# A change to a kernel

A Trainium2 kernel in Tile for eight cores. Each change is traced through the code before it is run; then its result is given, and at the end why.

## The inputs

From the reference program:

~~~python
kernel_name = 'mk_hybrid_d1_jaxref_r8_b96e72'
~~~

The reference program's inputs, by name, type and shape, before any split over the cores:

~~~text
L0_attn_a_input_data: bfloat16 [16, 256, 128]
L0_attn_a_qk: bfloat16 [128, 128]
L0_attn_a_ov: bfloat16 [128, 128]
L0_attn_b_ln1_g: bfloat16 [128]
L0_attn_b_ln1_b: bfloat16 [128]
L0_attn_b_w_in: bfloat16 [128, 512]
L0_attn_b_w_conv: bfloat16 [256, 4]
L0_attn_b_b_conv: bfloat16 [256]
L0_attn_b_w_xproj: bfloat16 [256, 96]
L0_attn_b_w_dt: bfloat16 [64, 256]
L0_attn_b_b_dt: bfloat16 [256]
L0_attn_b_A_log: bfloat16 [256, 16]
L0_attn_b_Dp: bfloat16 [256]
L0_attn_b_w_out: bfloat16 [256, 128]
L0_attn_b_ln2_g: bfloat16 [128]
L0_attn_b_ln2_b: bfloat16 [128]
L0_attn_b_w_ff1: bfloat16 [128, 512]
L0_attn_b_b_ff1: bfloat16 [512]
L0_attn_b_w_ff2: bfloat16 [512, 128]
L0_attn_b_b_ff2: bfloat16 [128]
L0_ffn_Wg: bfloat16 [128, 8]
L0_ffn_W1: bfloat16 [8, 128, 256]
L0_ffn_W2: bfloat16 [8, 256, 128]
~~~

## The kernel

This version passes the check below.

~~~python
import numpy as np
from concourse import mybir
import concourse.bass as bass
AF = mybir.ActivationFunctionType
ALU = mybir.AluOpType
AX = mybir.AxisListType
BF = mybir.dt.bfloat16
F16 = mybir.dt.float16
F32 = mybir.dt.float32
GROUPS = [list(range(8))]
EPS = 1e-5
NIT = 6
CAP = 512.0
def input_shard_spec():
    return {"L0_attn_a_input_data": (("core_a", "core_b", "hbm"), None, None)}
def const_table():
    cols = []
    i = np.arange(128)
    j = i // 8
    oneh = (j[:, None] == np.arange(16)[None, :]).astype(np.float32)
    oneh = np.concatenate([oneh, np.full((128, 1), 2.0 ** 14, np.float32)], axis=1)
    thr0 = (2.0 ** -(16.0 - j))[:, None]
    tmul = ((j + 1.0) / 17.0)[:, None]
    delta = np.array([2.0 ** -16] + [2.0 ** -(17.0 - k) for k in range(1, 16)])
    delta = np.broadcast_to(delta[None, :], (128, 16))
    c17 = np.broadcast_to((17.0 ** -np.arange(NIT))[None, :], (128, NIT))
    deltaw = np.concatenate([delta, np.full((128, 1), 2.0 ** -16)], axis=1)
    deltaw[:, 0] = 0.0
    for a in (oneh, thr0, tmul, delta, c17, deltaw):
        cols.append(np.asarray(a, np.float32))
    return np.ascontiguousarray(np.concatenate(cols, axis=1))
def kernel(tc, ins, outs):
    nc = tc.nc
    I = {k.replace("L0_", ""): v for k, v in ins.items()}
    x_in, out = I["attn_a_input_data"], outs[0]
    B = lambda k: I["attn_b_" + k]
    with (
        tc.sbuf_pool(name="w", bufs=1) as W,
        tc.sbuf_pool(name="s", bufs=1) as S,
        tc.sbuf_pool(name="r", bufs=2) as R,
    ):
        ps = {}
        def mm(shape, dt=F32, tag="mm"):
            pool, bufs = ps["pool"], ps["bufs"]
            return pool.tile(shape, dt, name=tag, tag=tag, bufs=bufs[tag])
        def big(shape, dt=F32):
            return mm(shape, dt, "big")
        V, A, G, T = nc.vector, nc.scalar, nc.gpsimd, nc.tensor
        x0 = S.tile([128, 4, 128], BF, name="x0")
        for b in range(2):
            (nc.sync if b == 0 else nc.scalar).dma_start(out=x0[:, 2 * b:2 * b + 2, :].rearrange("p k d -> p (k d)"), in_=x_in[b].rearrange("(p k) d -> p (k d)", k=2))
        qk = W.tile([128, 128], BF, name="qk")
        ov = W.tile([128, 128], BF, name="ov")
        wg = W.tile([128, 8], BF, name="wg")
        nc.sync.dma_start(out=qk[:], in_=I["attn_a_qk"][:, :])
        nc.sync.dma_start(out=ov[:], in_=I["attn_a_ov"][:, :])
        nc.sync.dma_start(out=wg[:], in_=I["ffn_Wg"][:, :])
        tab = const_table()
        NT = tab.shape[1]
        ct = W.tile([128, NT], F32, name="ct")
        ctab = nc.inline_tensor(tab, name="ctab")
        nc.sync.dma_start(out=ct[:], in_=ctab[:, :])
        w1 = W.tile([128, 8, 256], BF, name="w1")
        w2 = W.tile([128, 8, 2, 128], BF, name="w2")
        for e in range(0, 8, 2):
            nc.sync.dma_start(out=w1[:, e:e + 2, :], in_=I["ffn_W1"][e:e + 2].rearrange("e d f -> d e f"))
            nc.sync.dma_start(out=w2[:, e:e + 2], in_=I["ffn_W2"][e:e + 2].rearrange("e (c f) d -> f e c d", c=2))
        win = W.tile([128, 512], BF, name="win")
        nc.sync.dma_start(out=win[:], in_=B("w_in")[:, :])
        wcb = W.tile([128, 256, 4], BF, name="wcb")
        nc.sync.dma_start(out=wcb[:].rearrange("p a b -> p (a b)"), in_=B("w_conv").rearrange("a b -> (a b)").partition_broadcast(128))
        wxp = W.tile([128, 2, 96], BF, name="wxp")
        nc.sync.dma_start(out=wxp[:], in_=B("w_xproj").rearrange("(c d) n -> d c n", c=2))
        wdt = W.tile([64, 256], BF, name="wdt")
        nc.sync.dma_start(out=wdt[:], in_=B("w_dt")[:, :])
        wout = W.tile([128, 2, 128], BF, name="wout")
        nc.sync.dma_start(out=wout[:], in_=B("w_out").rearrange("(c d) n -> d c n", c=2))
        wf1 = W.tile([128, 512], BF, name="wf1")
        nc.sync.dma_start(out=wf1[:], in_=B("w_ff1")[:, :])
        wf2 = W.tile([128, 4, 128], BF, name="wf2")
        nc.sync.dma_start(out=wf2[:], in_=B("w_ff2").rearrange("(c d) n -> d c n", c=4))
        alog = W.tile([128, 2, 16], BF, name="alog")
        nc.sync.dma_start(out=alog[:], in_=B("A_log").rearrange("(c d) n -> d c n", c=2))
        rows = W.tile([14, 128], BF, name="rows")
        r0 = 0
        for nm, c in (("ln1_g", 1), ("ln1_b", 1), ("ln2_g", 1), ("ln2_b", 1), ("b_conv", 2), ("b_dt", 2), ("Dp", 2), ("b_ff1", 4)):
            nc.sync.dma_start(out=rows[r0:r0 + c, :], in_=B(nm).rearrange("(c d) -> c d", c=c))
            r0 += c
        bf2b = W.tile([128, 128], BF, name="bf2b")
        nc.sync.dma_start(out=bf2b[:], in_=B("b_ff2")[:].partition_broadcast(128))
        oneh = ct[:, 0:17]
        thr0 = ct[:, 17:18]
        tmul = ct[:, 18:19]
        delta = ct[:, 19:35]
        c17 = ct[:, 35:35 + NIT]
        deltaw = ct[:, 35 + NIT:52 + NIT]
        id16 = W.tile([128, 128], F16, name="id16")
        idb = W.tile([128, 128], BF, name="idb")
        ident_t = W.tile([128, 128], F32, name="ident")
        ident = ident_t[:]
        maskb = W.tile([128, 3, 128], BF, name="maskb")
        mhalf = W.tile([128, 8], F32, name="mhalf")
        cmat = W.tile([128, 128], F32, name="cmat")
        idrep = W.tile([128, 128, 8], F16, name="idrep")
        wgc = W.tile([128, 8], F32, name="wgc")
        man0 = tc.manual_schedule(engines={mybir.EngineType.PE, mybir.EngineType.Activation, mybir.EngineType.DVE, mybir.EngineType.Pool})
        man0.__enter__()
        G.memset(mhalf[:], -0.5)
        wz = W.tile([128, 512], F16, name="wz")
        V.memset(wz[:], 0.0)
        def warm(t, n, cols=512):
            for _ in range(n):
                T.matmul(t[:, 0:cols], wz[:, 0:128], wz[:, 0:cols], start=True, stop=True)
        def iden(t):
            G.memset(t[:], 0.0)
            G.affine_select(out=t[:], in_=t[:], pattern=[[-1, 128]], compare_op=ALU.not_equal, fill=1.0, base=0, channel_multiplier=1)
        iden(id16)
        wg32 = W.tile([128, 8], F32, name="wg32")
        iden(idb)
        G.memset(maskb[:], 0.0)
        for i, base in enumerate((0, -1, 0)):
            G.affine_select(out=maskb[:, i, :], in_=maskb[:, i, :], pattern=[[-1, 128]], compare_op=ALU.is_ge, fill=-1e30, base=base, channel_multiplier=1)
        def consts():
            iden(ident_t)
            G.tensor_copy(out=wg32[:], in_=wg[:])
            G.tensor_scalar(out=cmat[:], in0=ident, scalar1=-1.0 / 128.0, scalar2=1.0, op0=ALU.add, op1=ALU.mult)
            G.tensor_copy(out=idrep[:], in_=id16[:, :, None].to_broadcast([128, 128, 8]))
        def consts2():
            wgp = mm([128, 8])
            T.matmul(wgp[:], cmat[:], wg32[:], start=True, stop=True)
            V.tensor_copy(out=wgc[:], in_=wgp[:])
        junk1 = W.tile([1, 8], F32, name="junk1")
        def preload(f, after):
            A.activation(junk1[0:1, 0:1], after, f)
        def rstd(var_ap, n, name, scale=1.0, eps=EPS):
            ve = R.tile([128, n], F32, name=name + "v", tag=name + "v")
            V.tensor_scalar(out=ve[:], in0=var_ap, scalar1=scale, scalar2=eps, op0=ALU.mult, op1=ALU.add)
            rs = R.tile([128, n], F32, name=name + "r", tag=name + "r")
            G.tensor_tensor(out=rs[:], in0=ve[:], in1=mhalf[:, 0:n], op=ALU.pow)
            return rs
        def stats(xt, name):
            st = R.tile([128, 2, 6], F32, name=name + "s", tag=name + "s")
            mv = R.tile([128, 2, 2], F32, name=name + "m", tag=name + "m")
            for k in range(2):
                V.bn_stats(out=st[:, k, :], in_=xt[:, k, :])
            for k in range(2):
                V.bn_aggr(out=mv[:, k, :], in_=st[:, k, :])
            return mv
        x1 = S.tile([128, 4, 128], F32, name="x1")
        SC = 1.0 / float(np.sqrt(128.0))
        def attn(pw, WARM):
            bs = range(2)
            xb = [x0[:, 2 * b:2 * b + 2, :] for b in bs]
            h, hT, qT, hvs, sc, P, ri, PT, tp, mvs, rss = ([None, None] for _ in range(11))
            for b in bs:
                mvs[b] = stats(xb[b], "la")
                rss[b] = rstd(mvs[b][:, :, 1], 2, "la")
            consts()
            for b in bs:
                h[b] = R.tile([128, 2, 128], F16, name="h", tag="h")
                tp[b] = mm([128, 256], F16)
                for k in range(2):
                    V.tensor_scalar(out=h[b][:, k, :], in0=xb[b][:, k, :], scalar1=mvs[b][:, k, 0:1], scalar2=rss[b][:, k:k + 1], op0=ALU.subtract, op1=ALU.mult)
                    T.transpose(tp[b][:, k * 128:(k + 1) * 128], h[b][:, k, :], id16[:])
                hT[b] = R.tile([128, 256], F16, name="hT", tag="hT")
                if b == 0:
                    A.copy(hT[b][:], tp[b][:])
                else:
                    V.tensor_copy(out=hT[b][:], in_=tp[b][:])
            warm(pw, WARM["b"])
            for b in bs:
                qp = mm([128, 256])
                T.matmul(qp[:], qk[:], hT[b][:], start=True, stop=True)
                qT[b] = R.tile([128, 256], F16, name="qT", tag="qT")
                V.tensor_copy(out=qT[b][:], in_=qp[:])
            for b in bs:
                hv = mm([128, 2, 128])
                for k in range(2):
                    T.matmul(hv[:, k, :], hT[b][:, k * 128:(k + 1) * 128], ov[:], start=True, stop=True)
                hvs[b] = R.tile([128, 2, 128], F16, name="hvs", tag="hvs")
                A.copy(hvs[b][:], hv[:])
                sc[b] = mm([128, 2, 256])
                for k in range(2):
                    T.matmul(sc[b][:, k, :], qT[b][:, k * 128:(k + 1) * 128], hT[b][:], start=True, stop=False)
                    T.matmul(sc[b][:, k, :], idb[:], (maskb[:, 0:2, :] if k == 0 else maskb[:, 0:3:2, :]), start=False, stop=True)
            sms = []
            for b in bs:
                mx = R.tile([128, 2], F32, name="mx", tag="mx")
                nmx = R.tile([128, 2], F32, name="nmx", tag="nmx")
                sm = R.tile([128, 2], F32, name="sm", tag="sm")
                sms.append(sm)
                P[b] = R.tile([128, 2, 256], F16, name="P", tag="P")
                V.reduce_max(mx[:], sc[b][:], axis=AX.X)
                G.tensor_scalar(out=nmx[:], in0=mx[:], scalar1=-SC, scalar2=1.0, op0=ALU.mult, op1=ALU.mult)
                for k in range(2):
                    A.activation(P[b][:, k, :], sc[b][:, k, :], AF.Exp, bias=nmx[:, k:k + 1], scale=SC, accum_out=sm[:, k:k + 1])
            prep_wj()
            consts2()
            warm(pw, WARM["c"])
            PT, o = {}, {}
            def pt_(b, k):
                PT[b, k] = R.tile([128, 2, 128], F16, name="PT", tag="PT", bufs=4)
                pt = mm([128, 2, 128], F16)
                for j in range(2):
                    T.transpose(pt[:, j, :], P[b][:, k, j * 128:(j + 1) * 128], id16[:])
                V.tensor_copy(out=PT[b, k][:], in_=pt[:])
            def o_(b, k):
                o[b, k] = mm([128, 128])
                for j in range(2):
                    T.matmul(o[b, k][:], PT[b, k][:, j, :], hvs[b][:, j, :], start=(j == 0), stop=(j == 1))
            def x1_(b, k):
                V.scalar_tensor_tensor(out=x1[:, 2 * b + k, :], in0=o[b, k][:], scalar=ri[b][:, k:k + 1], in1=xb[b][:, k, :], op0=ALU.mult, op1=ALU.add)
            def ri_(b):
                ri[b] = R.tile([128, 2], F32, name="ri", tag="ri")
                V.reciprocal(ri[b][:], sms[b][:])
            pt_(0, 0)
            warm(pw, 1)
            pt_(0, 1)
            warm(pw, 1)
            o_(0, 0)
            pt_(1, 0)
            warm(pw, 1)
            ri_(0)
            x1_(0, 0)
            o_(0, 1)
            pt_(1, 1)
            warm(pw, 1)
            x1_(0, 1)
            o_(1, 0)
            o_(1, 1)
            ri_(1)
            x1_(1, 0)
            x1_(1, 1)
        def moe_tiles(tag):
            d = {}
            d["p"] = S.tile([128, 4, 8], F32, name="p" + tag)
            d["snd"] = S.tile([128, 512], F32, name="snd" + tag, tag="snd")
            d["rcv"] = S.tile([128, 512], F32, name="rcv" + tag, tag="rcv")
            d["thr"] = S.tile([128, 8, 1], F32, name="thr" + tag)
            d["y"] = S.tile([128, 4, 8, 128], F16, name="y", tag="ymoe")
            for b in range(2):
                d["hT", b] = S.tile([128, 256], F16, name="hT%d%s" % (b, tag))
            d["dense"] = moe_dense(d, {2: 2} if tag == "1" else {}, tag == "1")
            d["grp"] = [[0], [1]]
            return d
        def gate_t(b, xt, d, nw=0):
            xb = xt[:, 2 * b:2 * b + 2, :]
            tp = mm([128, 256])
            warm(tp, nw, 256)
            for k in range(2):
                T.transpose(tp[:, k * 128:(k + 1) * 128], xb[:, k, :], ident)
            d["tp", b] = tp
        def gate_c(b, d, eng):
            xT = R.tile([128, 256], F32, name="xT", tag="xT")
            if eng is A:
                A.copy(xT[:], d["tp", b][:])
            else:
                eng.tensor_copy(out=xT[:], in_=d["tp", b][:])
            d["xT", b] = xT
        def gate_s(b, xt, d, agg=True):
            n = 2 * len(d["grp"][b])
            if b == d["grp"][b][0]:
                d["mv", b] = R.tile([128, n, 2], F32, name="gmv%d" % n, tag="gmv%d" % n)
            else:
                d["mv", b] = d["mv", d["grp"][b][0]]
            d["st", b] = R.tile([128, 2, 6], F32, name="gst", tag="gst")
            for k in range(2):
                V.bn_stats(out=d["st", b][:, k, :], in_=xt[:, 2 * b + k, :])
            if agg:
                gate_g(b, d)
        def gate_g(b, d):
            o = 2 * b - 2 * d["grp"][b][0]
            for k in range(2):
                V.bn_aggr(out=d["mv", b][:, o + k, :], in_=d["st", b][:, k, :])
        def gate_l(b, d):
            b0 = d["grp"][b][0]
            if b == b0:
                d["lg", b] = mm([128, 2 * len(d["grp"][b]), 8], tag=ps["lg"])
            for k in range(2):
                T.matmul(d["lg", b0][:, 2 * (b - b0) + k, :], d["xT", b][:, k * 128:(k + 1) * 128], wgc[:], start=True, stop=True)
        def gate_r(bs, d):
            n = 2 * len(bs)
            d["rs", bs[0]] = R.tile([128, n], F32, name="grs%d" % n, tag="grs%d" % n)
            ve = R.tile([128, n], F32, name="gve%d" % n, tag="gve%d" % n)
            V.tensor_scalar(out=ve[:], in0=d["mv", bs[0]][:, :, 1], scalar1=1.0, scalar2=EPS, op0=ALU.mult, op1=ALU.add)
            G.tensor_tensor(out=d["rs", bs[0]][:], in0=ve[:], in1=mhalf[:, 0:n], op=ALU.pow)
        def gate_m(bs, d):
            b0, n = bs[0], 2 * len(bs)
            lm = R.tile([128, n], F32, name="lmx%d" % n, tag="lmx%d" % n)
            V.reduce_max(lm[:], d["lg", b0][:], axis=AX.X)
            l2 = R.tile([128, n, 8], F32, name="l2%d" % n, tag="l2%d" % n)
            d["l2", b0] = l2
            V.tensor_tensor(out=l2[:], in0=d["lg", b0][:], in1=lm[:, :, None].to_broadcast([128, n, 8]), op=ALU.subtract)
        def gate_e(bs, d):
            b0, n = bs[0], 2 * len(bs)
            l2, rs = d["l2", b0], d["rs", b0]
            V.tensor_tensor(out=l2[:], in0=l2[:], in1=rs[:, :, None].to_broadcast([128, n, 8]), op=ALU.mult)
            d["ex", b0] = R.tile([128, n, 8], F32, name="ex%d" % n, tag="ex%d" % n)
            A.activation(d["ex", b0][:], l2[:], AF.Exp)
        def gate_x(bs, d):
            b0, n = bs[0], 2 * len(bs)
            d["sx", b0] = R.tile([128, n], F32, name="sx%d" % n, tag="sx%d" % n)
            V.reduce_sum(d["sx", b0][:], d["ex", b0][:], axis=AX.X)
        def gate_i(bs, d):
            b0, n = bs[0], 2 * len(bs)
            d["rx", b0] = R.tile([128, n], F32, name="rx%d" % n, tag="rx%d" % n)
            V.reciprocal(d["rx", b0][:], d["sx", b0][:])
        def gate_p(bs, d):
            b0, n = bs[0], 2 * len(bs)
            ex, rx = d["ex", b0], d["rx", b0]
            for b in bs:
                o = 2 * (b - b0)
                pr = R.tile([128, 2, 16, 8], F32, name="pr", tag="pr")
                V.tensor_tensor(out=pr[:], in0=ex[:, o:o + 2, None, :].to_broadcast([128, 2, 16, 8]), in1=rx[:, o:o + 2, None, None].to_broadcast([128, 2, 16, 8]), op=ALU.mult)
                d["pr", b] = pr
        def gate_w(b, d, n):
            if ("rp", b) not in d:
                d["rp", b] = mm([128, 256], tag=ps["rp"])
            warm(d["rp", b], n, 256)
        def gate_n(b, d):
            gate_w(b, d, 0)
            rp = d["rp", b]
            for k in range(2):
                T.transpose(rp[:, k * 128:(k + 1) * 128], d["pr", b][:, k].rearrange("p a b -> p (a b)"), ident)
            V.tensor_copy(out=d["snd"][:, b * 256:(b + 1) * 256], in_=rp[:])
        def gate_q(bs, d):
            b0, n = bs[0], 2 * len(bs)
            V.tensor_tensor(out=d["p"][:, 2 * b0:2 * b0 + n, :], in0=d["ex", b0][:], in1=d["rx", b0][:, :, None].to_broadcast([128, n, 8]), op=ALU.mult)
        def gate_nb(bs, d):
            b0, n = bs[0], 2 * len(bs)
            d["nb", b0] = R.tile([128, n], F32, name="gnb%d" % n, tag="gnb%d" % n)
            V.scalar_tensor_tensor(out=d["nb", b0][:], in0=d["mv", b0][:, :, 0], scalar=-1.0, in1=d["rs", b0][:], op0=ALU.mult, op1=ALU.mult)
        def gate_h(b, xt, d, eng, ks=(0, 1)):
            b0 = d["grp"][b][0]
            mv, rs = d["mv", b0], d["rs", b0]
            if ks[0] == 0:
                d["h", b] = R.tile([128, 2, 128], F16, name="hm", tag="hm")
            h = d["h", b]
            for k in ks:
                o = 2 * (b - b0) + k
                if eng is A:
                    A.activation(h[:, k, :], xt[:, 2 * b + k, :], AF.Identity, bias=d["nb", b0][:, o:o + 1], scale=rs[:, o:o + 1])
                else:
                    eng.tensor_scalar(out=h[:, k, :], in0=xt[:, 2 * b + k, :], scalar1=mv[:, o, 0:1], scalar2=rs[:, o:o + 1], op0=ALU.subtract, op1=ALU.mult)
        def gate_hT(b, d):
            d["hps", b] = mm([128, 256], F16)
            for k in range(2):
                T.transpose(d["hps", b][:, k * 128:(k + 1) * 128], d["h", b][:, k, :], id16[:])
        def gate_hc(b, d, eng):
            if eng is A:
                A.copy(d["hT", b][:], d["hps", b][:])
            else:
                eng.tensor_copy(out=d["hT", b][:], in_=d["hps", b][:])
        def moe_dense(d, nw, early):
            seq = [(b, e) for b in range(2) for e in range(8)]
            hps, hgs = {}, {}
            def up(i):
                b, e = seq[i]
                wide = ps["hp"] == "big"
                if not wide or i % 2 == 0:
                    hps[i] = mm([128, 2, 256], tag=ps["hp"]) if not wide else big([128, 4, 256])
                hp = hps[i][:] if not wide else hps[i - i % 2][:, 2 * (i % 2):2 * (i % 2) + 2, :]
                for f in range(2):
                    T.matmul(hp[:, f, :], w1[:, e, f * 128:(f + 1) * 128], d["hT", b][:], start=True, stop=True)
                hps[i, 0] = hp
            def gelu(i):
                hgs[i] = R.tile([128, 2, 256], F16, name="hg", tag="hg", bufs=4)
                A.activation(hgs[i][:], hps[i, 0], AF.Gelu)
            def down(i, yp):
                b, e = seq[i]
                for k in range(2):
                    for i2 in range(2):
                        for f in range(2):
                            T.matmul(yp[:, k, i2, :], hgs[i + i2][:, f, k * 128:(k + 1) * 128], w2[:, e + i2, f, :], start=(f == 0), stop=(f == 1))
            def copy(p, yp):
                b, e = seq[2 * p]
                A.copy(d["y"][:, 2 * b:2 * b + 2, e:e + 2, :], yp[:])
            for i in range(2):
                up(i)
            gelu(0)
            gelu(1)
            up(2)
            up(3)
            yield 0
            for p in range(1, 9):
                if p < 8:
                    gelu(2 * p)
                    gelu(2 * p + 1)
                if p == 1 and early:
                    up(4)
                    up(5)
                yp = mm([128, 2, 2, 128])
                warm(yp[:].rearrange("p a b c -> p (a b c)"), nw.get(p, 0))
                down(2 * p - 2, yp)
                if 1 < p < 7:
                    up(2 * p + 2)
                    up(2 * p + 3)
                if p < 8:
                    yield p
                if p == 1 and not early:
                    up(4)
                    up(5)
                copy(p - 1, yp)
            warm(mm([128, 512]) if ps["hp"] == "mm" else big([128, 512]), 4)
        def exchange(dst, src, **pat):
            with tc.collective(replica_groups=GROUPS, shared_outs=[dst], sems=1) as cc:
                inc = cc.remote_dma_broadcast_einops(dst, src, remote_sem=cc.sems[0], **pat)
                cc.wait_inc(cc.sems[0], inc, acquire=[dst])
        def moe_core(d, tag, hook=None):
            exchange(d["rcv"][:], d["snd"][:], rearrange="R (j S) f -> S (j R) f")
            dense = d["dense"]
            lo = S.tile([128, 1], F32, name="lo" + tag)
            thr = S.tile([128, 1], F32, name="th" + tag)
            w = S.tile([128, 1], F32, name="w" + tag)
            WT = S.tile([128, NIT], F32, name="wt" + tag)
            TW = S.tile([128, NIT], F32, name="tw" + tag)
            UT = S.tile([128, NIT, 17], F32, name="ut" + tag)
            UL = S.tile([128, NIT, 17], F32, name="ul" + tag)
            junk = S.tile([128, 512], BF, name="jk" + tag, tag="jk")
            thr = [thr0] + [S.tile([128, 1], F32, name="th%d%s" % (i, tag))[:] for i in range(1, NIT)]
            with tc.manual_schedule(engines={mybir.EngineType.DVE, mybir.EngineType.PE, mybir.EngineType.Activation}):
                if hook:
                    hook[0]()
                for it in range(NIT):
                    next(dense)
                    cnt = R.tile([128, 1], F32, name="cnt", tag="cnt")
                    V.tensor_scalar(out=junk[:], in0=d["rcv"][:], scalar1=thr[it], scalar2=2.0 ** -4, op0=ALU.is_ge, op1=ALU.add, accum_out=cnt[:])
                    if it == 1:
                        V.tensor_scalar(out=TW[:, 1:NIT], in0=c17[:, 0:NIT - 1], scalar1=w[:], scalar2=tmul, op0=ALU.mult, op1=ALU.mult)
                        V.tensor_copy(out=UT[:, :, 0:16], in_=WT[:, :, None].to_broadcast([128, NIT, 16]))
                    if it >= 2:
                        g = R.tile([128, 17], F32, name="g2", tag="g2")
                        V.scalar_tensor_tensor(out=g[:], in0=cps[:], scalar=CAP, in1=UL[:, it - 1, :], op0=ALU.is_ge, op1=ALU.mult, accum_out=lo[:])
                    if it == 2 and hook:
                        hook[2]()
                    if it >= 1:
                        if it == NIT - 1:
                            V.tensor_copy(out=UT[:, it, 16:17], in_=lo[:])
                        else:
                            V.tensor_copy(out=UL[:, it, 0:16], in_=WT[:, it:it + 1].to_broadcast([128, 16]))
                            V.tensor_tensor(out=UT[:, it, 16:17], in0=lo[:], in1=TW[:, it + 1:it + 2], op=ALU.add)
                            V.tensor_copy(out=UL[:, it, 16:17], in_=lo[:])
                    cp = mm([128, 17], tag=ps["cp"])
                    T.matmul(cp[:], cnt[:].to_broadcast([128, 128]), oneh, start=True, stop=True)
                    g = R.tile([128, 17], F32, name="g", tag="g")
                    if it == 1 and hook:
                        hook[1]()
                    if it == 0:
                        V.scalar_tensor_tensor(out=g[:, 0:16], in0=cp[:, 0:16], scalar=CAP, in1=delta, op0=ALU.is_ge, op1=ALU.mult, accum_out=lo[:])
                        gw_ = R.tile([128, 17], F32, name="gw", tag="gw")
                        V.scalar_tensor_tensor(out=gw_[:], in0=cp[:], scalar=CAP, in1=deltaw, op0=ALU.is_ge, op1=ALU.mult, accum_out=w[:])
                        V.scalar_tensor_tensor(out=thr[1], in0=w[:], scalar=tmul, in1=lo[:], op0=ALU.mult, op1=ALU.add)
                        V.tensor_scalar(out=WT[:], in0=c17, scalar1=w[:], scalar2=None, op0=ALU.mult)
                    else:
                        cps = cp
                        V.scalar_tensor_tensor(out=g[:], in0=cp[:], scalar=CAP, in1=UT[:, it, :], op0=ALU.is_ge, op1=ALU.mult, accum_out=(thr[it + 1] if it < NIT - 1 else lo[:]))
                for _ in dense:
                    pass
            exchange(d["thr"][:], lo[:], repeat="R p f -> S p R f")
        def moe_combine(d, tag, sink):
            p = d["p"]
            sel = S.tile([128, 4, 8], F32, name="sel" + tag)
            th = d["thr"].rearrange("p r f -> p (r f)")[:, None, :].to_broadcast([128, 4, 8])
            V.tensor_tensor(out=sel[:], in0=p[:], in1=th, op=ALU.is_ge)
            q = S.tile([128, 4, 8], F32, name="q" + tag)
            V.scalar_tensor_tensor(out=q[:], in0=sel[:], scalar=2.0 ** -120, in1=p[:], op0=ALU.max, op1=ALU.mult)
            M = S.tile([128, 4], F32, name="M" + tag)
            V.reduce_max(M[:], q[:], axis=AX.X)
            gt = S.tile([128, 4, 8], F16, name="gt" + tag)
            V.tensor_tensor(out=q[:], in0=q[:], in1=M[:, :, None].to_broadcast([128, 4, 8]), op=ALU.is_equal)
            V.tensor_tensor(out=gt[:], in0=q[:], in1=p[:], op=ALU.mult)
            dga = S.tile([128, 4, 128, 8], F16, name="dga" + tag, tag="db")
            gt32 = S.tile([128, 4, 8], F32, name="gt32" + tag)
            V.tensor_tensor(out=gt32[:], in0=q[:], in1=p[:], op=ALU.mult)
            def diag(a, lo_, hi_, eng):
                if eng is A:
                    for e in range(lo_, hi_):
                        A.mul(dga[:, a, :, e], id16[:], gt32[:, a, e:e + 1])
                else:
                    eng.tensor_tensor(out=dga[:, a, :, lo_:hi_], in0=idrep[:, :, lo_:hi_], in1=gt[:, a, None, lo_:hi_].to_broadcast([128, 128, hi_ - lo_]), op=ALU.mult)
            cms = []
            diag(2, 3, 6, G)
            diag(3, 0, 3, G)
            diag(0, 0, 4, V)
            diag(0, 4, 8, V)
            diag(1, 0, 8, V)
            diag(2, 0, 3, V)
            diag(2, 6, 8, A)
            diag(3, 3, 8, A)
            for a in range(4):
                cm = mm([128, 128])
                cms.append(cm)
                for e in range(8):
                    T.matmul(cm[:], dga[:, a, :, e], d["y"][:, a, e, :], start=(e == 0), stop=(e == 7))
                if a >= 1:
                    sink(a - 1, cms[a - 1])
            sink(3, cms[3])
        vecs = W.tile([128, 14], F32, name="vecs")
        wj = W.tile([128, 4, 256], F16, name="wj")
        nA = W.tile([128, 2, 16], F32, name="nA")
        bfp = W.tile([128, 4], F32, name="bfp")
        wf1g = W.tile([128, 512], F16, name="wf1g")
        b2c = W.tile([128, 1], BF, name="b2c")
        dDp = W.tile([128, 2, 128], F16, name="dDp")
        def prep_wj():
            for j in range(4):
                G.tensor_tensor(out=wj[:, j, :], in0=win[:, 0:256], in1=wcb[:, :, j], op=ALU.mult)
            A.activation(nA[:], alog[:], AF.Exp)
        def prep_a():
            vp = mm([128, 14])
            T.matmul(vp[:], rows[:], idb[0:14, 0:14], start=True, stop=True)
            V.tensor_copy(out=vecs[:], in_=vp[:])
            V.tensor_copy(out=b2c[:], in_=vecs[:, 3:4])
        bps = []
        def prep_c():
            V.tensor_tensor(out=bfp[:], in0=vecs[:, 10:14], in1=bps[0][:], op=ALU.add)
        def prep_b():
            G.tensor_scalar(out=nA[:], in0=nA[:], scalar1=-1.0, scalar2=1.0, op0=ALU.mult, op1=ALU.mult)
            bp_ = mm([128, 4])
            for c in range(4):
                T.matmul(bp_[:, c:c + 1], wf1[:, c * 128:(c + 1) * 128], b2c[:], start=True, stop=True)
            bps.append(bp_)
            G.tensor_scalar(out=wf1g[:], in0=wf1[:], scalar1=vecs[:, 2:3], scalar2=1.0, op0=ALU.mult, op1=ALU.mult)
            for c in range(2):
                G.tensor_scalar(out=dDp[:, c, :], in0=id16[:], scalar1=vecs[:, 8 + c:9 + c], scalar2=1.0, op0=ALU.mult, op1=ALU.mult)
        g1, b1, g2, b2 = (vecs[:, i:i + 1] for i in range(4))
        WARM = {"a": 9, "b": 1, "c": 2, "ln1": 6, "scan": 1, "tail1": 2, "tail2": 2}
        p1 = tc.tile_pool(name="ps1", bufs=1, space=bass.MemoryType.PSUM)
        ps["pool"] = p1.__enter__()
        ps["bufs"] = {"mm": 6, "cp": 2}
        ps["hp"] = "mm"
        ps["cp"] = "cp"
        ps["lg"] = "mm"
        ps["rp"] = "mm"
        d1 = moe_tiles("1")
        pw = mm([128, 512], tag="cp")
        warm(pw, WARM["a"])
        attn(pw, WARM)
        for b in range(2):
            gate_t(b, x1, d1)
            gate_c(b, d1, A)
        for b in range(2):
            gate_s(b, x1, d1)
            gate_r([b], d1)
        gate_h(0, x1, d1, G)
        gate_h(1, x1, d1, G)
        gate_l(0, d1)
        gate_l(1, d1)
        gate_w(0, d1, 13)
        gate_m([0], d1)
        gate_e([0], d1)
        gate_m([1], d1)
        gate_e([1], d1)
        preload(AF.Gelu, d1["ex", 1][0:1, 0, 0:1])
        for f in (gate_x, gate_i, gate_p):
            f([0], d1)
            f([1], d1)
        gate_n(0, d1)
        gate_hT(0, d1)
        gate_hc(0, d1, A)
        gate_n(1, d1)
        next(d1["dense"])
        gate_hT(1, d1)
        gate_q([0], d1)
        gate_q([1], d1)
        gate_hc(1, d1, A)
        man0.__exit__(None, None, None)
        moe_core(d1, "1", (prep_a, prep_b, prep_c))
        x2 = S.tile([128, 4, 128], F32, name="x2")
        mv1, rts, sts = [], [], []
        def sink1(a, cm):
            if a % 2 == 0:
                sts.append(R.tile([128, 2, 6], F32, name="st1", tag="st1"))
            st = sts[a // 2]
            V.tensor_tensor(out=x2[:, a, :], in0=x1[:, a, :], in1=cm[:], op=ALU.add)
            V.bn_stats(out=st[:, a % 2, :], in_=x2[:, a, :])
            if a == 1:
                fin1(0)
        def fin1(b):
            mv = R.tile([128, 2, 2], F32, name="mv1", tag="mv1")
            for k in range(2):
                V.bn_aggr(out=mv[:, k, :], in_=sts[b][:, k, :])
            mv1.append(mv)
            rts.append(rstd(mv[:, :, 1], 2, "l1t", scale=1.0 + EPS, eps=EPS * EPS))
        tT = S.tile([128, 2, 259], F16, name="tT")
        G.memset(tT[:, :, 0:3], 0.0)
        ET = mybir.EngineType
        man = tc.manual_schedule(engines={ET.PE, ET.Activation, ET.DVE, ET.Pool})
        man.__enter__()
        moe_combine(d1, "1", sink1)
        preload(AF.Silu, d1["y"][0:1, 3, 7, 0:1])
        p1.__exit__(None, None, None)
        p2 = tc.tile_pool(name="ps2", bufs=1, space=bass.MemoryType.PSUM, reuse_waits="tile")
        ps["pool"] = p2.__enter__()
        ps["bufs"] = {"big": 2, "yp": 2, "mm": 2}
        ps["hp"] = "big"
        ps["cp"] = "yp"
        ps["lg"] = "yp"
        ps["rp"] = "yp"
        u = S.tile([128, 4, 128], F32, name="u")
        zs = S.tile([128, 2, 512], F16, name="zs")
        xm = S.tile([128, 2, 512], F16, name="xm")
        dl = S.tile([128, 2, 512], F32, name="dl")
        us = {(c, b): S.tile([128, 256], F16, name="us%d%d" % (c, b)) for c in range(2) for b in range(2)}
        uT = {(c, b): S.tile([128, 2, 128], F16, name="uT%d%d" % (c, b)) for c in range(2) for b in range(2)}
        bt = S.tile([128, 4, 16], F32, name="bt")
        db = S.tile([128, 4, 16, 128], F16, name="db", tag="db")
        cb = S.tile([128, 16, 512], F16, name="cb", tag="cb")
        dx = S.tile([96, 512], F16, name="dx")
        yz = S.tile([128, 2, 512], F16, name="yz")
        x3 = S.tile([128, 4, 128], F32, name="x3")
        cscr = nc.dram_tensor("cscr", [16, 512], F16)
        d2 = moe_tiles("2")
        x2b = S.tile([128, 4, 128], F32, name="x2b")
        pw = mm([128, 512], tag="yp")
        xp = [big([128, 512]) for c in range(2)]
        zp = [None, None]
        def norm1(b):
            n = R.tile([128, 2, 128], F16, name="n1", tag="n1")
            tp = mm([128, 2, 128], F16)
            for k in range(2):
                V.tensor_scalar(out=n[:, k, :], in0=x2[:, 2 * b + k, :], scalar1=mv1[b][:, k, 0:1], scalar2=rts[b][:, k:k + 1], op0=ALU.subtract, op1=ALU.mult)
                T.transpose(tp[:, k, :], n[:, k, :], id16[:])
                if k == 0:
                    warm(pw, 1, 256)
            A.activation(tT[:, b, 3:259].rearrange("q (p k) -> q k p", k=2), tp[:], AF.Identity, bias=b1, scale=g1)
        def zproj(b):
            zp[b] = mm([128, 2, 256], tag="yp" if b else "mm")
            for c in range(2):
                T.matmul(zp[b][:, c, :], win[:, 256 + c * 128:384 + c * 128], tT[:, b, 3:259], start=True, stop=True)
        def inproj(b, c):
            for j in range(4):
                T.matmul(xp[c][:, b * 256:(b + 1) * 256], wj[:, j, c * 128:(c + 1) * 128], tT[:, b, j:j + 256], start=(j == 0), stop=(j == 3))
        def zsilu(b):
            A.activation(zs[:, :, b * 256:(b + 1) * 256], zp[b][:], AF.Silu)
        warm(pw, 4)
        fin1(1)
        norm1(0)
        warm(pw, 2)
        zproj(0)
        inproj(0, 0)
        zsilu(0)
        norm1(1)
        inproj(0, 1)
        zproj(1)
        inproj(1, 0)
        inproj(1, 1)
        zsilu(1)
        ru, nb = [], []
        for b in range(2):
            ru.append(rstd(mv1[b][:, :, 1], 2, "l1u"))
            nb.append(R.tile([128, 2], F32, name="nb", tag="nb"))
            V.scalar_tensor_tensor(out=nb[b][:], in0=mv1[b][:, :, 0], scalar=-1.0, in1=ru[b][:], op0=ALU.mult, op1=ALU.mult)
        dp = mm([96, 512])
        bp = mm([128, 4, 16])
        for c in range(2):
            A.activation(xm[:, c, :], xp[c][:], AF.Silu, bias=vecs[:, 4 + c:5 + c])
            T.matmul(dp[:], wxp[:, c, :], xm[:, c, :], start=(c == 0), stop=(c == 1))
        preload(AF.Softplus, xm[0:1, 1, 0:1])
        V.tensor_copy(out=dx[:], in_=dp[:])
        nc.sync.dma_start(out=cscr[:, :], in_=dx[80:96, :])
        warm(pw, 2)
        for a in range(4):
            for c in range(2):
                T.matmul(bp[:, a, :], xm[:, c, a * 128:(a + 1) * 128], wxp[:, c, 64:80], start=(c == 0), stop=(c == 1))
        V.tensor_copy(out=bt[:], in_=bp[:])
        for b in range(2):
            nc.sync.dma_start(out=cb[:, 0:4, b * 256:(b + 1) * 256], in_=cscr[0:4, b * 256:(b + 1) * 256].partition_broadcast(128))
        for q in range(1, 4):
            nc.sync.dma_start(out=cb[:, 4 * q:4 * q + 4, :], in_=cscr[4 * q:4 * q + 4, :].partition_broadcast(128))
        for c in range(2):
            lp = big([128, 512])
            T.matmul(lp[:], wdt[:, c * 128:(c + 1) * 128], dx[0:64, :], start=True, stop=True)
            A.activation(dl[:, c, :], lp[:], AF.Softplus, bias=vecs[:, 6 + c:7 + c])
        def diag_b(eng, a, q):
            eng.tensor_tensor(out=db[:, a, 4 * q:4 * q + 4, :], in0=id16[:, None, :].to_broadcast([128, 4, 128]), in1=bt[:, a, 4 * q:4 * q + 4, None].to_broadcast([128, 4, 128]), op=ALU.mult)
        def b4(t, c):
            return t[:, c, :].rearrange("p (b t) -> p b t", b=2)
        def us_dl(eng, c):
            for b in range(2):
                sl = slice(b * 256, b * 256 + 256)
                eng.tensor_tensor(out=us[c, b][:], in0=dl[:, c, sl], in1=xm[:, c, sl], op=ALU.mult)
                eng.memset(dl[:, c, b * 256:b * 256 + 1], 1.0e30)
        def uT_c(c):
            if c == 0:
                ups = [mm([128, 2, 128], F16)[:] for b in range(2)]
            else:
                t = mm([128, 4, 128], F16)
                ups = [t[:, 0:2], t[:, 2:4]]
            for b in range(2):
                for k in range(2):
                    T.transpose(ups[b][:, k, :], us[c, b][:, k * 128:(k + 1) * 128], id16[:])
                if c == 0:
                    V.tensor_copy(out=uT[c, b][:], in_=ups[b])
            for b in range(2 * c):
                A.copy(uT[c, b][:], ups[b])
        diag_b(V, 0, 0)
        diag_b(V, 1, 0)
        us_dl(V, 0)
        uT_c(0)
        diag_b(G, 2, 0)
        diag_b(G, 3, 0)
        for a in range(4):
            diag_b(G, a, 1)
        us_dl(G, 1)
        for a in range(4):
            diag_b(G, a, 2)
        groups = [(c, q, b) for c in range(2) for q in range(4) for b in range(2)]
        ats, bpt, hct, ypt = {}, {}, {}, {}
        def exps(c, q):
            t = R.tile([128, 2, 4, 256], F32, name="at", tag="at", bufs=4)
            ats[c, q] = t
            dv = b4(dl, c)
            if (c, q) == (0, 0):
                for b in range(2):
                    for n in range(4):
                        A.activation(t[:, b, n, :], dv[:, b, :], AF.Exp, scale=nA[:, c, 4 * q + n:4 * q + n + 1])
            else:
                for n in range(4):
                    A.activation(t[:, :, n, :], dv, AF.Exp, scale=nA[:, c, 4 * q + n:4 * q + n + 1])
        def bps(g):
            c, q, b = groups[g]
            if g == 0:
                bpt[g] = [mm([128, 2, 256], tag="yp")[:] for n2 in range(2)]
            else:
                t = big([128, 4, 256])
                bpt[g] = [t[:, 0:2], t[:, 2:4], t]
            for n2 in range(2):
                for k in range(2):
                    T.matmul(bpt[g][n2][:, :, k * 128:(k + 1) * 128], uT[c, b][:, k, :], db[:, 2 * b + k, 4 * q + 2 * n2:4 * q + 2 * n2 + 2, :], start=True, stop=True)
        def scan(g):
            c, q, b = groups[g]
            hs = R.tile([128, 4, 256], F16, name="hs", tag="hs", bufs=4)
            for n0, n1 in ([(i, i + 1) for i in range(4)] if g == 0 else [(0, 4)]):
                src = bpt[g][n0 // 2][:, n0 % 2, :] if g == 0 else bpt[g][2][:].rearrange("p a b -> p (a b)")
                V.tensor_tensor_scan(out=hs[:, n0:n1].rearrange("p a b -> p (a b)"), data0=ats[c, q][:, b, n0:n1].rearrange("p a b -> p (a b)"), data1=src, initial=0.0, op0=ALU.mult, op1=ALU.add)
            if g == 15:
                yzm(1, 0)
            hc = R.tile([128, 4, 256], F16, name="hc", tag="hc", bufs=4)
            hct[g] = hc
            eng = V if g < 2 or g >= 14 else G
            for n0, n1 in ([(0, 2), (2, 4)] if g == 15 else [(0, 4)]):
                eng.tensor_tensor(out=hc[:, n0:n1], in0=hs[:, n0:n1], in1=cb[:, 4 * q + n0:4 * q + n1, b * 256:(b + 1) * 256], op=ALU.mult)
        def yacc(g):
            c, q, b = groups[g]
            if q == 0:
                ypt[c, b] = mm([128, 256], tag="yp")
                T.matmul(ypt[c, b][:], dDp[:, c, :], xm[:, c, b * 256:(b + 1) * 256], start=True, stop=False)
            yv = ypt[c, b][:]
            for n in range(4):
                T.matmul(yv, id16[:], hct[g][:, n, :], start=False, stop=(q == 3 and n == 3))
        def yzm(c, b):
            V.tensor_tensor(out=yz[:, c, b * 256:(b + 1) * 256], in0=ypt[c, b][:], in1=zs[:, c, b * 256:(b + 1) * 256], op=ALU.mult)
        for i in range(3):
            exps(0, i)
        bps(0)
        bps(1)
        pw2 = mm([128, 512])
        for g in range(16):
            if g % 2 == 0 and 3 <= g // 2 + 2 < 8:
                exps((g // 2 + 2) // 4, (g // 2 + 2) % 4)
            scan(g)
            if g == 0:
                for a in range(4):
                    for n in range(12, 16):
                        A.mul(db[:, a, n, :], id16[:], bt[:, a, n:n + 1])
            if g == 3:
                uT_c(1)
            if g + 2 < 16:
                bps(g + 2)
            if g == 14:
                yacc(13)
                yacc(14)
                warm(pw2, 3)
                continue
            if g == 15:
                continue
            if 2 <= g < 14:
                warm(pw2, 4 if g == 13 else WARM["scan"])
            if g == 9:
                yzm(0, 0)
                yzm(0, 1)
            if g >= 1:
                yacc(g - 1)
            if g == 12:
                G.tensor_tensor(out=x2b[:], in0=x2[:], in1=bf2b[:, None, :].to_broadcast([128, 4, 128]), op=ALU.add)
            if g == 5:
                for a in range(4):
                    A.activation(u[:, a, :], x2[:, a, :], AF.Identity, bias=nb[a // 2][:, a % 2:a % 2 + 1], scale=ru[a // 2][:, a % 2:a % 2 + 1])
        preload(AF.Gelu_apprx_tanh, ats[1, 3][0:1, 0, 3, 0:1])
        mo4 = [mm([128, 2, 128]) for b in range(2)]
        u2, xs, mv2, hn, fgs, fos = ([None, None] for _ in range(6))
        def outp(b):
            for k in range(2):
                for c in range(2):
                    T.matmul(mo4[b][:, k, :], yz[:, c, b * 256:(b + 1) * 256].rearrange("p (t k) -> p k t", k=2)[:, k, :], wout[:, c, :], start=(c == 0), stop=(c == 1))
        sts2 = {}
        def ln2_u(b):
            u2[b] = R.tile([128, 2, 128], F32, name="u2", tag="u2")
            V.tensor_tensor(out=u2[b][:], in0=u[:, 2 * b:2 * b + 2, :], in1=mo4[b][:], op=ALU.add)
        def ln2_s(b):
            sts2[b] = R.tile([128, 2, 6], F32, name="st2", tag="st2")
            for k in range(2):
                V.bn_stats(out=sts2[b][:, k, :], in_=u2[b][:, k, :])
        def ln2_a(b):
            mv = R.tile([128, 2, 2], F32, name="mv2", tag="mv2")
            for k in range(2):
                V.bn_aggr(out=mv[:, k, :], in_=sts2[b][:, k, :])
            mv2[b] = (mv, rstd(mv[:, :, 1], 2, "l2"))
            xs[b] = R.tile([128, 2, 128], F32, name="xs", tag="xs")
            G.tensor_tensor(out=xs[b][:], in0=x2b[:, 2 * b:2 * b + 2, :], in1=u2[b][:], op=ALU.add)
        n2s = {}
        def ln2_b(b, k):
            mv, rs = mv2[b]
            if k == 0:
                n2s[b] = (R.tile([128, 2, 128], F16, name="n2", tag="n2"), mm([128, 256], F16, tag="yp"))
            n, tp = n2s[b]
            V.tensor_scalar(out=n[:, k, :], in0=u2[b][:, k, :], scalar1=mv[:, k, 0:1], scalar2=rs[:, k:k + 1], op0=ALU.subtract, op1=ALU.mult)
            T.transpose(tp[:, k * 128:(k + 1) * 128], n[:, k, :], id16[:])
            if k == 1:
                hn[b] = R.tile([128, 256], F16, name="h2T", tag="h2T")
                if b == 0:
                    A.copy(hn[b][:], tp[:])
                else:
                    V.tensor_copy(out=hn[b][:], in_=tp[:])
        fpre = {}
        def ffn_warm(b, n):
            if b not in fpre:
                fpre[b] = big([128, 2, 256])
            warm(fpre[b][:].rearrange("p a b -> p (a b)"), n)
        def ffn1(b, c2):
            if c2 == 0:
                fgs[b] = R.tile([128, 4, 256], F16, name="fg", tag="fg")
            fp = fpre.pop(b) if c2 == 0 and b in fpre else big([128, 2, 256])
            for c in range(2 * c2, 2 * c2 + 2):
                T.matmul(fp[:, c % 2, :], wf1g[:, c * 128:(c + 1) * 128], hn[b][:], start=True, stop=True)
            for c in range(2 * c2, 2 * c2 + 2):
                A.activation(fgs[b][:, c, :], fp[:, c % 2, :], AF.Gelu_apprx_tanh, bias=bfp[:, c:c + 1])
        def ffn2(b, mid=None):
            if b == 0:
                fo = mm([128, 2, 128], tag="yp")
                for k in range(2):
                    for c in range(4):
                        T.matmul(fo[:, k, :], fgs[b][:, c, k * 128:(k + 1) * 128], wf2[:, c, :], start=(c == 0), stop=(c == 3))
                V.tensor_tensor(out=x3[:, 0:2, :], in0=xs[b][:], in1=fo[:], op=ALU.add)
                return
            fo = [mm([128, 128], tag="yp") for k in range(2)]
            for c0, c1 in ((0, 3), (3, 4)):
                for k in range(2):
                    for c in range(c0, c1):
                        T.matmul(fo[k][:], fgs[b][:, c, k * 128:(k + 1) * 128], wf2[:, c, :], start=(c == 0), stop=(c == 3))
            for k in range(2):
                V.tensor_tensor(out=x3[:, 2 + k, :], in0=xs[b][:, k, :], in1=fo[k][:], op=ALU.add)
                if k == 0:
                    mid()
        outp(0)
        yacc(15)
        ln2_u(0)
        yzm(1, 1)
        ln2_s(0)
        outp(1)
        ffn_warm(0, 5)
        ln2_a(0)
        ln2_u(1)
        ln2_s(1)
        ln2_b(0, 0)
        ln2_b(0, 1)
        ffn_warm(0, 2)
        ln2_a(1)
        ffn1(0, 0)
        ffn1(0, 1)
        ln2_b(1, 0)
        ln2_b(1, 1)
        ffn_warm(1, 1)
        ffn1(1, 0)
        ffn2(0)
        ffn1(1, 1)
        gate_t(0, x3, d2)
        gate_s(0, x3, d2, False)
        gate_c(0, d2, V)
        gate_g(0, d2)
        preload(AF.Exp, fgs[1][0:1, 3, 0:1])
        ffn2(1, lambda: gate_r([0], d2))
        gw = big([128, 512])
        warm(gw, 2)
        gate_s(1, x3, d2, False)
        gate_h(0, x3, d2, G, (0,))
        gate_g(1, d2)
        gate_r([1], d2)
        gate_h(0, x3, d2, G, (1,))
        gate_h(1, x3, d2, G)
        xT1 = []
        for k in range(2):
            tp = mm([128, 128])
            T.transpose(tp[:], x3[:, 2 + k, :], ident)
            xT1.append(R.tile([128, 128], F32, name="xTk", tag="xTk"))
            A.copy(xT1[k][:], tp[:])
        gate_l(0, d2)
        gate_m([0], d2)
        gate_e([0], d2)
        d2["lg", 1] = mm([128, 2, 8], tag="yp")
        for k in range(2):
            T.matmul(d2["lg", 1][:, k, :], xT1[k][:], wgc[:], start=True, stop=True)
        gate_w(0, d2, 6)
        warm(gw, 2)
        gate_m([1], d2)
        gate_e([1], d2)
        preload(AF.Gelu, d2["ex", 1][0:1, 0, 0:1])
        for f in (gate_x, gate_i, gate_p):
            f([0], d2)
            f([1], d2)
        gate_n(0, d2)
        gate_hT(0, d2)
        gate_n(1, d2)
        gate_hc(0, d2, A)
        next(d2["dense"])
        gate_hT(1, d2)
        gate_q([0], d2)
        gate_q([1], d2)
        gate_hc(1, d2, A)
        man.__exit__(None, None, None)
        moe_core(d2, "2")
        x4 = [S.tile([128, 2, 128], BF, name="x4%d" % b) for b in range(2)]
        evs = [R.tile([128, 8, 256], BF, name="at", tag="at", bufs=4) for b in range(2)]
        of = out.rearrange("(r b) (p k) d -> b p r (k d)", b=2, k=2)
        def sink2(a, cm):
            V.tensor_tensor(out=x4[a // 2][:, a % 2, :], in0=x3[:, a, :], in1=cm[:], op=ALU.add)
        with tc.manual_schedule(engines={mybir.EngineType.PE, mybir.EngineType.Activation, mybir.EngineType.DVE}):
            moe_combine(d2, "2", sink2)
        with tc.collective(replica_groups=GROUPS, shared_outs=[evs[0][:], evs[1][:]], sems=2) as cc:
            inc = [0, 0]
            for b in range(2):
                for k in range(2):
                    inc[b] += cc.remote_dma_broadcast_einops(evs[b][:, :, k * 128:(k + 1) * 128], x4[b][:, k, :], remote_sem=cc.sems[b], repeat="R p f -> S p R f")
            for b in range(2):
                cc.wait_inc(cc.sems[b], inc[b], acquire=[evs[b][:]])
        for b in range(2):
            for i in range(2):
                (nc.sync if i == 0 else nc.scalar).dma_start(out=of[b][:, 4 * i:4 * i + 4, :], in_=evs[b][:, 4 * i:4 * i + 4, :])
        p2.__exit__(None, None, None)
~~~

## The check

Each version is built for the chip and then run in the instruction-level simulator with its race detector on. The run must end, and the outputs must be finite and agree with the reference within bounds. A version can fail by a data race, a semaphore race, a deadlock, NaN or inf, wrong values, a read of memory that it has not written, or a refusal by the build. The simulator fills memory that was never written with NaN and refuses most reads of bytes that still belong to an earlier tile. Tile gives a tile its slot at its first write; tiles of one tag take their slots in the order in which the code first writes them, while other ready work may be reordered; a deadlock over slots is found when the kernel is built.

## Change 1, to the kernel above

~~~diff
--- before.py
+++ after.py
@@ -307,12 +307,7 @@
             V.reciprocal(d["rx", b0][:], d["sx", b0][:])
         def gate_p(bs, d):
             b0, n = bs[0], 2 * len(bs)
-            ex, rx = d["ex", b0], d["rx", b0]
-            for b in bs:
-                o = 2 * (b - b0)
-                pr = R.tile([128, 2, 16, 8], F32, name="pr", tag="pr")
-                V.tensor_tensor(out=pr[:], in0=ex[:, o:o + 2, None, :].to_broadcast([128, 2, 16, 8]), in1=rx[:, o:o + 2, None, None].to_broadcast([128, 2, 16, 8]), op=ALU.mult)
-                d["pr", b] = pr
+            V.tensor_tensor(out=d["p"][:, 2 * b0:2 * b0 + n, :], in0=d["ex", b0][:], in1=d["rx", b0][:, :, None].to_broadcast([128, n, 8]), op=ALU.mult)
         def gate_w(b, d, n):
             if ("rp", b) not in d:
                 d["rp", b] = mm([128, 256], tag=ps["rp"])
@@ -321,11 +316,8 @@
             gate_w(b, d, 0)
             rp = d["rp", b]
             for k in range(2):
-                T.transpose(rp[:, k * 128:(k + 1) * 128], d["pr", b][:, k].rearrange("p a b -> p (a b)"), ident)
+                T.transpose(rp[:, k * 128:(k + 1) * 128], d["p"][:, 2 * b + k, None, :].to_broadcast([128, 16, 8]), ident)
             V.tensor_copy(out=d["snd"][:, b * 256:(b + 1) * 256], in_=rp[:])
-        def gate_q(bs, d):
-            b0, n = bs[0], 2 * len(bs)
-            V.tensor_tensor(out=d["p"][:, 2 * b0:2 * b0 + n, :], in0=d["ex", b0][:], in1=d["rx", b0][:, :, None].to_broadcast([128, n, 8]), op=ALU.mult)
         def gate_nb(bs, d):
             b0, n = bs[0], 2 * len(bs)
             d["nb", b0] = R.tile([128, n], F32, name="gnb%d" % n, tag="gnb%d" % n)
@@ -561,8 +553,6 @@
         gate_n(1, d1)
         next(d1["dense"])
         gate_hT(1, d1)
-        gate_q([0], d1)
-        gate_q([1], d1)
         gate_hc(1, d1, A)
         man0.__exit__(None, None, None)
         moe_core(d1, "1", (prep_a, prep_b, prep_c))
@@ -884,10 +874,9 @@
         gw = big([128, 512])
         warm(gw, 2)
         gate_s(1, x3, d2, False)
-        gate_h(0, x3, d2, G, (0,))
         gate_g(1, d2)
         gate_r([1], d2)
-        gate_h(0, x3, d2, G, (1,))
+        gate_nb([0], d2)
         gate_h(1, x3, d2, G)
         xT1 = []
         for k in range(2):
@@ -896,27 +885,26 @@
             xT1.append(R.tile([128, 128], F32, name="xTk", tag="xTk"))
             A.copy(xT1[k][:], tp[:])
         gate_l(0, d2)
+        gate_h(0, x3, d2, A)
         gate_m([0], d2)
         gate_e([0], d2)
         d2["lg", 1] = mm([128, 2, 8], tag="yp")
         for k in range(2):
             T.matmul(d2["lg", 1][:, k, :], xT1[k][:], wgc[:], start=True, stop=True)
+        gate_hT(0, d2)
         gate_w(0, d2, 6)
         warm(gw, 2)
         gate_m([1], d2)
         gate_e([1], d2)
+        gate_hc(0, d2, A)
         preload(AF.Gelu, d2["ex", 1][0:1, 0, 0:1])
         for f in (gate_x, gate_i, gate_p):
             f([0], d2)
             f([1], d2)
         gate_n(0, d2)
-        gate_hT(0, d2)
         gate_n(1, d2)
-        gate_hc(0, d2, A)
         next(d2["dense"])
         gate_hT(1, d2)
-        gate_q([0], d2)
-        gate_q([1], d2)
         gate_hc(1, d2, A)
         man.__exit__(None, None, None)
         moe_core(d2, "2")
~~~

### Trace

1. The diff, hunk by hunk.
 - `gate_p`: the `pr` tile (tag "pr", [128,2,16,8]) goes. It now writes `d["p"][:, 2*b0:2*b0+n, :]`.
 - `gate_n`: each transpose reads `d["p"][:, 2*b+k, None, :].to_broadcast([128,16,8])`. `gate_q` is deleted.
 - First MoE: both `gate_q` calls go.
 - Second MoE: the two half `gate_h(0, ..., G, ...)` calls go and `gate_nb([0], d2)` comes in, a new [128,2] tile with tag "gnb2".
 - Second MoE: `gate_h(0, x3, d2, A)` follows `gate_l(0)`. `gate_hT(0)` moves before `gate_w`, `gate_hc(0)` moves before the Gelu preload, and the `gate_q` calls go.

2. Who writes `d["p"]` before the transposes? With b0=0, n=2 the write covers rows 0:2 from `ex` [128,2,8] times `rx` broadcast to [128,2,8]. With b0=1 it covers rows 2:4. `gate_n(0)` reads rows 0 and 1 and `gate_n(1)` reads rows 2 and 3. In both MoEs the loop `for f in (gate_x, gate_i, gate_p)` calls [0] and [1] before `gate_n(0)`. All four rows are therefore written before any read, and Tile tracks the VectorE-to-TensorE dependency through the tile. `moe_combine` reads all of `p` later and needs nothing more.

3. Are the sent values unchanged? Before, `pr[t,k,a,e] = ex*rx`, flattened so that column a*8+e held expert e. Now the view has steps [0,16],[1,8], so column a*8+e is again `p[t,2b+k,e]`. Column 0 is e=0, column 67 (a=8) is e=3, and column 127 is e=7. The product is the same fp32 multiply. The thresholds and the later `p >= th` compare still come from the same numbers, now literally the same bytes.

4. Is the three-dimensional step-0 operand legal in a transpose? The output `rp[:, k*128:(k+1)*128]` is [128,128] fp32 and the input names 16*8=128 elements per partition, also fp32. By the Trainium skill's SBUF page, dim 0 alone chooses the partitions and later dims are element steps along the partition, so a zero step is expressible. Dim 0 here is the 128 rows. A zero-step stationary operand already runs in `T.matmul(cp[:], cnt[:].to_broadcast([128, 128]), oneh, ...)`, and a 3-D moving operand meets a 2-D output in the `maskb[:, 0:2, :]` matmul. The combination inside `transpose` has no printed twin. The skill does not give the builder's shape check for it, so a small build risk remains without any line showing a refusal.

5. The new ScalarE normalisation: are its operands written? `gate_nb([0])` reads `d["mv",0][:,:,0]` and `d["rs",0]`. `gate_g(0, d2)` wrote the first. `gate_r([0], d2)` ran as the `mid` callback of `ffn2(1, ...)`, written earlier. `gate_h` with A uses `bias=d["nb", 0][:, o:o+1]`, o = 0 and 1, and `scale=rs[:, o:o+1]`. The result is x*rs - mean*rs, algebraically the old subtract and multiply. The Trainium skill's ScalarE page gives ACTIVATE as func(scale*in+bias) with [128,1] pointers allowed. The same Identity form already computes `u`. The function is correct and every operand has a writer.

6. Can the reversed "hm" order deadlock or alias? The tag has two slots in pool R. In the first MoE h0 and h1 took them, and their transposes finished long before. In the second, the code first writes h1 (GpSimd `gate_h(1)`), then h0 (ScalarE). Two tiles meet two free slots, and each is a fresh tile since `ks[0] == 0`. The names `d["h",0]` and `d["h",1]` stay distinct, so the swap only exchanges addresses.

7. The PSUM "mm" tag, bufs 2, in the second gate. First writes run: `gate_t` tp, xT1 tp k=0, tp k=1, hps0, hps1. hps0 needs one earlier tile released, namely tp k=0, by `A.copy(xT1[0])`. On ScalarE both copies precede `gate_h(0, A)`, which precedes the transposes that write hps0. hps1 needs tp k=1 released, by `A.copy(xT1[1])`, also earlier. `down`'s `yp = mm(...)` comes afterwards and needs `gate_hc(0)` and `gate_hc(1)`, both queued before it.

8. The "yp" tag: lg0, lg1, rp0, rp1 after the two `fo` tiles. rp0 starts at `gate_w(0, d2, 6)` and needs lg0's reader, the VectorE `gate_m([0])`, which is written before. rp1 starts in `gate_n(1)` and needs lg1's readers in `gate_m([1])`, also before. The moved `gate_hT(0)` takes no yp slot.

9. Does an in-order cycle arise across the manually scheduled engines?
 - TensorE: xT transposes, lg0, lg1, hps0, warms, rp0, rp1, dense, hps1.
 - ScalarE: xT copies, h0, exp0, exp1, hT0 copy, Gelu preload, Gelus, hT1 copy.
 - VectorE: stats, nb0, m0, e0, m1, e1, x/i/p.
 - GpSimd: the two pow operations, then h1.

 h0 waits on nb0, which waits on stats and the first pow. hps0 waits on h0. exp0 waits on lg0, which TensorE issued before hps0. exp1 waits on lg1, also before hps0. The hT0 copy waits on hps0. `next(d2["dense"])` waits on hT0, and the copy stands before it. Its `gelu(0)` and `gelu(1)` precede the hT1 copy on ScalarE and need only `up(0)` and `up(1)`, before hps1 on TensorE. Every edge points backward in program order, which leaves no cycle.

10. Is hps0 read by ScalarE while TensorE writes the same bank? TensorE then works in gw (tag big) and rp0 (tag yp). Two live tiles never share a bank under Tile, and the hT0 copy waits on the transposes.

11. First MoE after losing `gate_q`: only VectorE instructions vanish, with no wait that another reader relied on, because `p` now has its earlier writer. SBUF shrinks by the "pr" slots against 8-byte tiles.

12. Forecast: the dataflow, slots and engine orders all close. The riskiest new access is the broadcast `d["p"]` view as transpose input, closed for writes by `gate_p` and for form by the `cnt` broadcast and 3-D `maskb` operands. A build refusal of that 3-D form is the leftover doubt, and a pass is the likelier result.

Verdict before the run: it passes the check (chance of passing: 78 in 100).

### Result

The version was refused by the build.

~~~text
AssertionError: matmul: the stationary operand (lhsT) lowers to [[32, 128], [0, 16], [1, 8]], which must be a [K, M] pattern with exactly one free dimension (got 3 dims including the partition dim); slice or rearrange lhsT so its free dims merge (the compiler back end: "RHS AP can only have one free dimension")
~~~

## Trying a fix

The build refuses a matmul whose stationary operand is [[32, 128], [0, 16], [1, 8]]. That is a row of `d["p"]` (4*8 = 32 elements) over 128 partitions, 16 repeats at step 0 and 8 experts at step 1. It comes from the changed `T.transpose` in `gate_n`, whose input is the stationary operand. Steps 0 and 1 cannot merge into one free dimension. The two precedents differ: `cnt[:].to_broadcast([128, 128])` has one free dimension, and `maskb[:, 0:2, :]` is a moving operand. A repair can store the 16 copies contiguously, so that `p a b -> p (a b)` merges into 128 elements. A VectorE copy from `d["p"]` in `gate_p` does this before either transpose and keeps the single product, without `gate_q`. No other printed stationary operand keeps two unmergeable free dimensions.

~~~diff
--- before.py
+++ after.py
@@ -309,4 +309,8 @@
             b0, n = bs[0], 2 * len(bs)
             V.tensor_tensor(out=d["p"][:, 2 * b0:2 * b0 + n, :], in0=d["ex", b0][:], in1=d["rx", b0][:, :, None].to_broadcast([128, n, 8]), op=ALU.mult)
+            for b in bs:
+                pr = R.tile([128, 2, 16, 8], F32, name="pr", tag="pr")
+                V.tensor_copy(out=pr[:], in_=d["p"][:, 2 * b:2 * b + 2, None, :].to_broadcast([128, 2, 16, 8]))
+                d["pr", b] = pr
         def gate_w(b, d, n):
             if ("rp", b) not in d:
@@ -317,5 +321,5 @@
             rp = d["rp", b]
             for k in range(2):
-                T.transpose(rp[:, k * 128:(k + 1) * 128], d["p"][:, 2 * b + k, None, :].to_broadcast([128, 16, 8]), ident)
+                T.transpose(rp[:, k * 128:(k + 1) * 128], d["pr", b][:, k].rearrange("p a b -> p (a b)"), ident)
             V.tensor_copy(out=d["snd"][:, b * 256:(b + 1) * 256], in_=rp[:])
         def gate_nb(bs, d):
~~~

Each transpose now reads 128 contiguous fp32 elements of `pr`, the form that the passing kernel used. The fp32 copy keeps the bits of `d["p"]`, so thresholds and selection compare the same numbers. Tag "pr" returns with two slots of 1 KiB per partition, as before the change. The new risk is what the refusal hid: the reordered ScalarE normalisation in the second gate and the "gnb2" tile of 8 bytes. Their dependencies close in the code, so a pass is likely. Chance of passing: 90 in 100.

The patched version passed the check.

The patched version passed, so the flattened `pr` operand is accepted and the check finds nothing wrong with the reordered second gate; it was not run on a chip. The patch cures the fault. It gives up dropping the `pr` tile: each `gate_p` call now issues two VectorE instructions, the product and a copy, while `gate_q` stays out. The copy could likely stand in `gate_n` before the transposes, which no run tested.

## Why change 1 failed

A transpose's input is the stationary operand of a matmul, and outside the DoubleRow modes a stationary operand must lower to exactly one free dimension. The rule comes from the build's message. Before the change `pr` protected these lines: it stored its 16 copies in memory, so `rearrange("p a b -> p (a b)")` merged steps 8 and 1 into one run.

On a chip. The build refuses this version, so no program exists and nothing reaches a chip.

The trace in hindsight. Step 4 went wrong. It raised the right place but took "a zero-step stationary operand already runs" in `cnt[:].to_broadcast([128, 128])` together with "a 3-D moving operand" in the `maskb[:, 0:2, :]` matmul as support. Neither shows a stationary operand with two free dimensions. The step admitted that the combination "has no printed twin", and step 12 still counted it as closed "for form".

The code gave a strong hint: the removed line flattened its operand with `rearrange("p a b -> p (a b)")`, and every other transpose source and every stationary operand printed has, or merges to, one free dimension; the `diag` slices such as `dga[:, a, :, e]` do too. Step 3 had even written out the steps [0,16],[1,8], but used them only to check the values, not to ask whether they merge.

Steps 5 to 9, on the ScalarE change, the slots and the engine orders, reach conclusions that the patched version bears out, since it keeps those lines and passes.

To carry over. When a change feeds a broadcast, sliced or rearranged view straight to a TensorE transpose or to a matmul as its stationary operand, write out its [step, count] pairs and check that the free dims merge into one; a moving operand with more dims is no precedent.
